# A change to a kernel

A Trainium2 kernel in Tile for eight cores. Each change is traced through the code before it is run; then its result is given, and at the end why.

## The inputs

From the reference program:

~~~python
kernel_name = 'mk_rec_standalone_d1_rec_r8_6b3016'
~~~

The reference program's inputs, by name, type and shape, before any split over the cores:

~~~text
r_x: bfloat16 [512, 40, 64]
L0_rec_Wq0: bfloat16 [128, 64]
L0_rec_Wk0: bfloat16 [128, 64]
L0_rec_Wv0: bfloat16 [128, 64]
L0_rec_Wr0: bfloat16 [128, 64]
L0_rec_lnw0: bfloat16 [128]
L0_rec_lnb0: bfloat16 [128]
L0_rec_Wq1: bfloat16 [128, 128]
L0_rec_Wk1: bfloat16 [128, 128]
L0_rec_Wv1: bfloat16 [128, 128]
L0_rec_Wr1: bfloat16 [128, 128]
L0_rec_lnw1: bfloat16 [128]
L0_rec_lnb1: bfloat16 [128]
L0_rec_Wq2: bfloat16 [128, 128]
L0_rec_Wk2: bfloat16 [128, 128]
L0_rec_Wv2: bfloat16 [128, 128]
L0_rec_Wr2: bfloat16 [128, 128]
L0_rec_lnw2: bfloat16 [128]
L0_rec_lnb2: bfloat16 [128]
L0_rec_Wf: bfloat16 [1, 5120]
L0_rec_bf: bfloat16 [1]
~~~

## The kernel

This version passes the check below. Parts that the changes do not touch are left out, as marked.

~~~python
import concourse.bass as bass
from concourse import mybir
FP = mybir.dt.float32
BF = mybir.dt.bfloat16
U32 = mybir.dt.uint32
AF = mybir.ActivationFunctionType
OP = mybir.AluOpType
ET = mybir.EngineType
P0 = "L0_rec_"
B, F, E = 64, 40, 64
CHUNKS = [4, 4, 4, 4, 4, 2]
FIRST = [sum(CHUNKS[:i]) for i in range(len(CHUNKS))]
NBLK = 22
EPS = 1e-5
def input_shard_spec():
    return {"r_x": (("core_a", "core_b", "hbm"), None, None)}
def kernel(tc, ins, outs):
# ... lines 18 to 20 left out
    xt = x[:, :, :].rearrange("b f i -> (b f) i")
    nchunk = len(CHUNKS)
    with (
# ... lines 24 to 26 left out
        tc.manual_schedule(engines={ET.PE, ET.DVE, ET.Activation, ET.Pool, ET.SP}),
    ):
        w0 = cp.tile([128, 4, E], BF, name="w0")
        wn = cp.tile([128, 2, 4, 128], BF, name="wn")
        lnrow = cp.tile([128, 128], BF, name="lnrow")
# ... lines 32 to 55 stand in the diff
        warm = cp.tile([128, 512], BF, name="warm")
        nc.vector.memset(warm[:].bitcast(U32), 0)
        identf = cp.tile([128, 128], FP, name="identf")
        nc.gpsimd.affine_select(
            out=identf[:], in_=onesf[:], pattern=[[1, 128]], compare_op=OP.is_equal,
            fill=0.0, base=0, channel_multiplier=-1,
        )
        banks = ps.tile([128, 8, 512], FP, name="banks")
        cur = []
        def bank(shape, dt=FP, i=0):
            v = banks[:, cur[i], :]
            if dt == BF:
                v = v.bitcast(BF)
            n = 1
            for d in shape[1:]:
                n *= d
            v = v[0 : shape[0], 0:n]
            if len(shape) == 3:
                v = v.rearrange("p (a b) -> p a b", b=shape[2])
# ... lines 75 to 81 stand in the diff
        mk0 = cp.tile([128, 3], FP, name="mk0")
# ... lines 83 to 91 stand in the diff
            vt.append(wp.tile([120, nb, 2, 65], BF, name=f"vt{c}"))
            ec.append(wp.tile([120, 2, nb * 40], BF, name=f"ec{c}"))
            Ex.append(wp.tile([120, 2 * n + 8], BF, name=f"Ex{c}"))
# ... lines 95 to 125 stand in the diff
        onesc = cp.tile([128, 1], BF, name="onesc")
# ... lines 127 to 149 stand in the diff
            nc.vector.memset(meanc[:], 1.0 / 128)
        lnf = cp.tile([128, 6], FP, name="lnf")
        lnb = cp.tile([128, 6], BF, name="lnb")
        def prep_ln_pe():
            pln = T["pln"] = bank([128, 128], BF)
            nc.tensor.transpose(pln[:], lnrow[:], ident[:])
        def prep_ln_ev():
            nc.vector.tensor_copy(out=lnf[:], in_=T["pln"][:, 0:6])
            nc.vector.tensor_copy(out=lnb[:], in_=T["pln"][:, 0:6])
        def prep_w_pe(l):
# ... lines 160 to 173 stand in the diff
            pb = T["pb", l] = bank([128, 2], FP)
            wr = T["wr", l]
            bcol = lnb[:, 2 * l - 1 : 2 * l]
            nc.tensor.matmul(pb[:, 0:1], wr[:, 0, :], bcol, start=True, stop=True)
            nc.tensor.matmul(pb[:, 1:2], wr[:, 2, :], bcol, start=True, stop=False)
            nc.tensor.matmul(pb[:, 1:2], wr[:, 3, :], bcol, start=False, stop=True)
        def prep_bias(l):
            nc.vector.tensor_scalar(out=W[l][1][:], in0=T["pb", l][:, 0:1], scalar1=0.125, scalar2=None, op0=OP.mult)
            nc.vector.tensor_copy(out=W[l][2][:], in_=T["pb", l][:, 1:2])
        def prep_f_pe():
# ... lines 184 to 196 stand in the diff
            nc.vector.tensor_copy(out=G[:], in_=T["pg"][:, 0:F])
            ks = cp.tile([1, 1], FP, name="ks")
            nc.vector.tensor_reduce(out=ks[:], in_=T["pg"][0:1, F : 2 * F], axis=mybir.AxisListType.X, op=OP.add)
            nb_ = cp.tile([1, 1], FP, name="nb_")
            nc.vector.tensor_scalar(out=nb_[:], in0=ks[:], scalar1=bfs[:], scalar2=-1.0, op0=OP.add, op1=OP.mult)
            W[3] = [G, nb_]
        Drs = cp.tile([120, NBLK], FP, name="Drs")
        RL = cp.tile([120, 3, 2 * NBLK], FP, name="RL")
        W = {
            l: [cp.tile([128, 4, 128], BF, name=f"WT{l}"), cp.tile([128, 1], FP, name=f"bq{l}"), cp.tile([128, 1], FP, name=f"br{l}")]
# ... lines 207 to 227 stand in the diff
            nc.tensor.matmul(pk[:], W[l][0][:, 1, :], hT[c][:, 0:n], start=True, stop=True)
# ... lines 229 to 237 stand in the diff
            else:
# ... lines 239 to 245 stand in the diff
            if eng == "Act":
                nc.scalar.activation(dst, s, AF.Identity)
            elif eng == "DVE":
                nc.vector.tensor_copy(out=dst, in_=s)
            else:
                nc.gpsimd.tensor_scalar(out=dst, in0=s, scalar1=1.0, scalar2=1.0, op0=OP.mult, op1=OP.mult)
        def A_v(eng, l, c):
            nb, bpb, bs, n, M = geo(c)
            dst = vt[c][0:bs, :, :, 0:64]
            s = T["pv", c][0:bs].rearrange("p n (h d) -> p n h d", h=2)
            if eng == "Act":
                nc.scalar.activation(dst, s, AF.Identity)
            else:
                nc.vector.tensor_copy(out=dst, in_=s)
        def B_pe(l, c):
# ... lines 261 to 266 stand in the diff
                        r = slice(64 * hh, 64 * hh + 64)
                        o = (i * bpb + b) * bs
                        nc.tensor.matmul(
                            S[hh][0:M, i * 40 : i * 40 + 40],
                            kx[c][r, o : o + M],
                            qT[c][r, i * bs + b * 40 : i * bs + b * 40 + 40],
                            start=(b == 0), stop=(b == bpb - 1),
                        )
        def B_exp(eng, l, c):
            nb, bpb, bs, n, M = geo(c)
            nc.scalar.activation(ec[c][:], T["S", c][0:bs, :, 0 : nb * 40], AF.Exp)
        def B_ex(b, eng, l, c):
            nb, bpb, bs, n, M = geo(c)
# ... lines 280 to 286 left out
        def C_pe(l, c):
            nb, bpb, bs, n, M = geo(c)
            if nb == 4:
                O = T["O", c] = banks[:, cur[0] : cur[0] + 2, 0 : nb * 65].rearrange("p h (n d) -> p h n d", d=65)
            else:
# ... lines 292 to 298 stand in the diff
        def rl_of(l, c):
            nb, bpb, bs, n, M = geo(c)
            return RL[:, l, 2 * FIRST[c] : 2 * FIRST[c] + 2 * nb].rearrange("p (h n) -> p h n", h=2)
        def C_rl(eng, l, c):
            nb, bpb, bs, n, M = geo(c)
            nc.vector.reciprocal(out=rl_of(l, c), in_=T["O", c][0:bs, :, :, 64])
        def C_tmp(eng, l, c):
            nb, bpb, bs, n, M = geo(c)
            nc.vector.tensor_tensor(
                out=tmp[c][:].rearrange("p n (h d) -> p h n d", h=2), in0=T["O", c][0:bs, :, :, 0:64],
                in1=rl_of(l, c).unsqueeze(3).broadcast_to([bs, 2, nb, 64]), op=OP.mult,
            )
# ... lines 311 to 323 stand in the diff
                if l == 0:
                    nc.vector.tensor_scalar(out=yT[c][:, 0:n], in0=T["py", c][:], scalar1=0.0, scalar2=None, op0=OP.max)
                else:
                    nc.vector.tensor_scalar(out=yT[c][:, 0:n], in0=T["py", c][:], scalar1=W[l][2][:], scalar2=0.0, op0=OP.add, op1=OP.max)
            elif l == 0:
                nc.scalar.activation(yT[c][:, 0:n], T["py", c][:], AF.Relu)
            else:
                nc.scalar.activation(yT[c][:, 0:n], T["py", c][:], AF.Relu, bias=W[l][2][:])
        def D_sq(eng, l, c):
            nb, bpb, bs, n, M = geo(c)
# ... lines 334 to 338 left out
        def D_yg(eng, l, c):
            nb, bpb, bs, n, M = geo(c)
# ... lines 341 to 346 left out
        def E_pe(l, c):
            nb, bpb, bs, n, M = geo(c)
            st = T["st", c] = bank([128, nb, 3], FP)
# ... lines 350 to 356 left out
        def E_m2(eng, l, c):
            nb, bpb, bs, n, M = geo(c)
            m2 = T["m2", c] = wp.tile([bs, nb], FP, tag=f"m2{c}", name=f"m2{l}_{c}")
            nc.scalar.activation(m2[:], T["st", c][0:bs, :, 0], AF.Square)
        def E_var(eng, l, c):
            nb, bpb, bs, n, M = geo(c)
            var = T["var", c] = wp.tile([bs, nb], FP, tag=f"var{c}", name=f"var{l}_{c}")
            nc.vector.tensor_tensor(out=var[:], in0=T["st", c][0:bs, :, 1], in1=T["m2", c][:], op=OP.subtract)
# ... lines 365 to 371 stand in the diff
            nc.scalar.activation(ln[:], T["ve", c][:], AF.Ln)
        def E_rs(eng, l, c):
            nb, bpb, bs, n, M = geo(c)
            r = T["rs", c] = wp.tile([bs, nb], FP if l == 2 else BF, tag=f"rs{c}_{l // 2}", name=f"rs{l}_{c}")
            nc.scalar.activation(r[:], T["ln", c][:], AF.Exp, scale=-0.5)
        def F_pbc(l, c):
            nb, bpb, bs, n, M = geo(c)
# ... lines 379 to 383 left out
                )
        def F_h(eng, l, c):
            nb, bpb, bs, n, M = geo(c)
            nc.vector.tensor_tensor(out=hT[c][:, 0:n], in0=yT[c][:, 0:n], in1=T["pbc", c][:], op=OP.mult)
# ... lines 388 to 394 stand in the diff
        flag = cp.tile([1, 1], mybir.dt.int32, name="flag")
        def guard_clamp(eng, l, n):
            e = nc.gpsimd if eng == "Pool" else nc.vector
            e.tensor_scalar(out=clam[:, l : l + n], in0=RL[:, l : l + n], scalar1=1e-30, scalar2=1e30, op0=OP.max, op1=OP.min)
        def guard_eq(eng, l, n):
# ... lines 400 to 404 left out
        def guard_pe():
            T["ok"] = bank([1, 2], FP)
            nc.tensor.matmul(T["ok"], onesf[0:120, 0:1], okc[:], start=True, stop=True)
        def guard_flag():
            s1 = cp.tile([1, 1], FP, name="oksum")
            nc.vector.tensor_reduce(out=s1[:], in_=T["ok"], axis=mybir.AxisListType.X, op=OP.add)
            nc.vector.tensor_scalar(out=flag[:], in0=s1[:], scalar1=120.0 * 6 * NBLK - 0.5, scalar2=None, op0=OP.is_lt)
        ops = []
        def op(fn, eng, deps=(), prio=0.0, alloc=None, frees=(), ready=0.0):
# ... lines 414 to 452 stand in the diff
            for c in range(nchunk):
                nb, bpb, bs, n, M = geo(c)
                P = l * nchunk + c
                k = n / 360
                u = (l, c)
                def S(fn):
                    return lambda fn=fn, l=l, c=c: fn(l, c)
                def V(fn):
                    return lambda e, fn=fn, l=l, c=c: fn(e, l, c)
                hin = X["h", l - 1, c]
                wd = WD[l]
                bias = 93 if l else 0
                aq = op(S(A_pq), {"PE": 20 + n * PEC}, [hin, *wd], P, "g")
# ... lines 466 to 474 stand in the diff
                be = op(V(B_exp), {"Act": 50 + nb * 80 * 0.84}, [bp], P, frees=[bp])
                bx = [
                    op(lambda e, l=l, c=c, b=b: B_ex(b, e, l, c), {"Pool": 230 + nb * 80 * 0.84, "DVE": 125 + nb * 80 * 0.27}, [be], P)
                    for b in range(bpb)
# ... lines 479 to 482 left out
                ct = op(V(C_tmp), {"DVE": 70 + nb * 128 * 1.04}, [cr], P, frees=[cp_])
                dp = op(S(D_pe), {"PE": 20 + 2 * n * PEC}, [ct], P, "g")
                dr = op(V(D_relu), {"Act": 50 + n * 0.84 + bias, "DVE": 65 + n * 1.04 + (60 if l else 0)}, [dp], P, frees=[dp])
                ds = op(V(D_sq), {"DVE": 68 + n * 0.52, "Act": 93 + n * 0.84, "Pool": 230 + n * 2.3}, [dr], P)
                dg = op(V(D_yg), {"DVE": 68 + n * 0.52, "Pool": 230 + n * 2.3}, [dr, *WD[3]], P) if l == 2 else None
# ... lines 488 to 501 stand in the diff
        g4 = op(lambda e: guard_eq(e, 2, 1), {"DVE": 115}, [g3], 3 * nchunk)
        g5 = op(lambda: guard_pe(), {"PE": 60}, [g2, g4], 3 * nchunk, "g")
        op(lambda e: guard_flag(), {"DVE": 130}, [g5], 3 * nchunk, frees=[g5])
        def schedule():
            slots = [0.0] * 8
            slot = {}
            free = {"PE": 0.0, "DVE": 0.0, "Act": 0.0, "Pool": 0.0}
            fin, start, where, ready = {}, {}, {}, {}
            left = [len(o["deps"]) for o in ops]
            users = [[] for _ in ops]
            for i, o in enumerate(ops):
                for d in o["deps"]:
# ... lines 514 to 520 stand in the diff
                    return min((max(slots[k], slots[k + 1]), k) for k in range(7))
                return min((slots[k], k) for k in range(8))
            for i in range(len(ops)):
                if left[i] == 0:
                    enter(i)
            while avail:
                best = None
                for i in avail:
                    o = ops[i]
                    r = ready[i]
                    if o["alloc"]:
# ... lines 532 to 538 stand in the diff
                st, _, i, e = best
                o = ops[i]
                avail.discard(i)
                start[i], where[i] = st, e
                fin[i] = st + o["eng"][e] * (1.6 if e == "PE" and st < 3400 else 1)
# ... lines 544 to 557 left out
        start, fin, where, slot = schedule()
# ... lines 559 to 567 left out
        def slow_path(mine):
            def sl(k, shape, dt=FP):
                cur[:] = [k]
                return bank(shape, dt)
            xb = cp.tile([F, 2, E], BF, name="s_x")
            hb = cp.tile([128, F], BF, name="s_h")
            qb = cp.tile([128, F], BF, name="s_q")
# ... lines 575 to 595 left out
            with tc.For_i(0, B, 1) as b:
                for d in range(2):
                    nc.sync.dma_start(out=xb[:, d, :], in_=x[bass.ds(b, 1), :, :].rearrange("b f i -> (b f) i"))
                px = sl(0, [128, F], BF)
                nc.tensor.transpose(px, xb[:].rearrange("p d i -> p (d i)"), ident[0:F, 0:F])
# ... lines 601 to 609 stand in the diff
                        pk = sl(2, [128, F])
# ... lines 611 to 617 stand in the diff
                        r = slice(64 * h, 64 * h + 64)
                        nc.tensor.matmul(banks[0:F, 4 + h, 0:F], qb[r, :], kb[r, :], start=True, stop=True)
                    S2 = banks[0:F, 4:6, 0:F]
                    nc.vector.tensor_reduce(out=mx[:], in_=S2, axis=mybir.AxisListType.X, op=OP.max)
                    nc.vector.tensor_tensor(out=Pe[:], in0=S2, in1=mx[:].unsqueeze(2).broadcast_to([F, 2, F]), op=OP.subtract)
# ... lines 623 to 625 left out
                    nc.vector.tensor_tensor(out=Pn[:], in0=Pe[:], in1=li[:].unsqueeze(2).broadcast_to([F, 2, F]), op=OP.mult)
                    pt = sl(6, [F, 2, F], BF)
                    for h in range(2):
                        nc.tensor.transpose(pt[:, h, :], Pn[:, h, :], ident[0:F, 0:F])
                    nc.vector.tensor_copy(out=Pt[:], in_=pt)
# ... lines 631 to 637 stand in the diff
                        nc.scalar.activation(yb[:], py, AF.Relu, bias=W[l][2][:])
                    nc.vector.tensor_tensor(out=y2[:], in0=yb[:], in1=yb[:], op=OP.mult)
                    st = sl(1, [F, 3])
                    nc.tensor.matmul(st[:, 0:1], yb[:], meanc[:], start=True, stop=True)
                    nc.tensor.matmul(st[:, 1:2], y2[:], meanc[:], start=True, stop=True)
# ... lines 643 to 651 left out
                    else:
                        nc.scalar.activation(rf[:], lg[:], AF.Exp, scale=-0.5)
                        nc.vector.tensor_tensor(out=yG[:], in0=yb[:], in1=W[3][0][:], op=OP.mult)
                        nc.tensor.matmul(st[:, 2:3], yG[:], onesc[:], start=True, stop=True)
                        nc.vector.tensor_tensor(out=dd[:], in0=st[:, 2:3], in1=rf[:], op=OP.mult)
                        pz1 = sl(2, [1, 1])
                        nc.tensor.matmul(pz1, onesf[0:F, 0:1], dd[:], start=True, stop=True)
                        nc.scalar.activation(e0[:], pz1, AF.Exp, scale=-1.0, bias=W[3][1][:])
# ... lines 660 to 679 stand in the diff
        every = cp.tile([1, 8, B], BF, name="every")
        with tc.collective(replica_groups=[list(range(8))], shared_outs=[every[:]], sems=1) as cc:
            (recv,) = cc.sems
            inc = cc.remote_dma_broadcast_einops(every[:], mine[:], remote_sem=recv, repeat="R p f -> S p R f")
            cc.wait_inc(recv, inc, acquire=[every[:]])
        nc.sync.dma_start(out=out[:, :].rearrange("n o -> o n"), in_=every[:].rearrange("p r f -> p (r f)"))
~~~

## The check

Each version is built for the chip and then run in the instruction-level simulator with its race detector on. The run must end, and the outputs must be finite and agree with the reference within bounds. A version can fail by a data race, a semaphore race, a deadlock, NaN or inf, wrong values, a read of memory that it has not written, or a refusal by the build. The simulator fills memory that was never written with NaN and refuses most reads of bytes that still belong to an earlier tile. Tile gives a tile its slot at its first write; tiles of one tag take their slots in the order in which the code first writes them, while other ready work may be reordered; a deadlock over slots is found when the kernel is built.

## Change 1, to the kernel above

~~~diff
--- before.py
+++ after.py
@@ -32,24 +32,30 @@
         wf = cp.tile([F, 128], BF, name="wf")
         bfs = cp.tile([1, 1], BF, name="bfs")
         xa = [wp.tile([120, nb, E], BF, name=f"xa{c}") for c, nb in enumerate(CHUNKS)]
-        rows = [(40 * (B - 3 * FIRST[c]) // nb if c == nchunk - 1 else 120) for c, nb in enumerate(CHUNKS)]
         nc.vector.memset(xa[-1][:].bitcast(U32), 0)
-        def xdma(eng, c):
-            nb = CHUNKS[c]
+        def xdma(c):
             t0 = FIRST[c] * 120
-            eng.dma_start(out=xa[c][0 : rows[c]], in_=xt[t0 : t0 + rows[c] * nb, :].rearrange("(p k) i -> p k i", k=nb))
-        xdma(nc.sync, 0)
+            full = min(CHUNKS[c], (B * F - t0) // 120)
+            nc.sync.dma_start(out=xa[c][:, 0:full, :], in_=xt[t0 : t0 + full * 120, :].rearrange("(k p) i -> p k i", p=120))
+            t0 += full * 120
+            if full < CHUNKS[c]:
+                nc.sync.dma_start(out=xa[c][0 : B * F - t0, full, :], in_=xt[t0 : B * F, :])
+        def wdma(l):
+            for i, n in enumerate("qkvr"):
+                nc.sync.dma_start(out=wn[:, l - 1, i, :], in_=ins[f"{P0}W{n}{l}"][:, :])
         nc.scalar.dma_start(out=w0[:, 0, :], in_=ins[f"{P0}Wq0"][:, :])
+        xdma(0)
         nc.scalar.dma_start(out=w0[:, 1, :], in_=ins[f"{P0}Wk0"][:, :])
         nc.sync.dma_start(out=w0[:, 2, :], in_=ins[f"{P0}Wv0"][:, :])
         nc.sync.dma_start(out=w0[:, 3, :], in_=ins[f"{P0}Wr0"][:, :])
-        for c in range(1, nchunk):
-            xdma(nc.sync, c)
-        for i, n in enumerate("qkvr"):
-            nc.sync.dma_start(out=wn[:, 0, i, :], in_=ins[f"{P0}W{n}1"][:, :])
-        XREADY = [2300 + (1130 + 565 * c if c else 0) for c in range(nchunk)]
-        WREADY = {1: 6000 + 565 * nchunk, 2: 12000 + 565 * nchunk}
-        LNREADY = 9500 + 565 * nchunk
+        xdma(1)
+        xdma(2)
+        wdma(1)
+        for c in range(3, nchunk):
+            xdma(c)
+        XREADY = [2400, 4100, 4700, 7600, 8200, 9300, 9900, 10500][: nchunk]
+        WREADY = {1: 7000, 2: 15500}
+        LNREADY = 13000
         nc.scalar.preload_act_table_set("natural_log_exp_and_others")
         onesf = cp.tile([128, 128], FP, name="onesf")
         nc.vector.memset(onesf[:], 1.0)
@@ -75,7 +81,7 @@
             elif len(shape) == 4:
                 v = v.rearrange("p (a b c) -> p a b c", b=shape[2], c=shape[3])
             return v
-        for i in range(5):
+        for i in range(4):
             nc.tensor.matmul(banks[:, 7, :], warm[:, 0:128], warm[:], start=True, stop=True)
         ident = cp.tile([128, 128], BF, name="ident")
         nc.vector.tensor_copy(out=ident[:], in_=identf[:])
@@ -83,9 +89,10 @@
         nc.gpsimd.affine_select(out=mk0[:], in_=onesf[:, 0:3], pattern=[[-40, 3]], compare_op=OP.is_ge, fill=0.0, base=0, channel_multiplier=1)
         mask = cp.tile([128, 3], FP, name="mask")
         nc.gpsimd.affine_select(out=mask[:], in_=mk0[:], pattern=[[40, 3]], compare_op=OP.is_ge, fill=0.0, base=39, channel_multiplier=-1)
-        kx, qT, hT, vt, ec, Ex, tmp, yT, sq = ([] for _ in range(9))
+        xh, kx, qT, hT, vt, ec, Ex, tmp, yT, sq = ([] for _ in range(10))
         for c, nb in enumerate(CHUNKS):
             n = nb * 120
+            xh.append(wp.tile([128, n // 2 + 8], BF, name=f"xh{c}"))
             kx.append(wp.tile([128, 3 * n + 8], BF, name=f"kx{c}"))
             qT.append(wp.tile([128, n], BF, name=f"qT{c}"))
             hT.append(wp.tile([128, n + 8], BF, name=f"hT{c}"))
@@ -95,31 +102,27 @@
             tmp.append(wp.tile([120, nb, 128], BF, name=f"tmp{c}"))
             yT.append(wp.tile([128, n + 8], BF, name=f"yT{c}"))
             sq.append(wp.tile([128, n + 8], BF, name=f"sq{c}"))
-        W0T = cp.tile([128, 2, 128], BF, name="W0T")
-        L0 = cp.tile([128, 128], BF, name="L0")
-        def init_chunk(c, eng):
-            eng.memset(kx[c][:].bitcast(U32), 0)
-            eng.memset(vt[c][:, :, :, 64:65], 1.0)
-        def init_small(c, eng):
+        L0 = cp.tile([128, 2, 128], BF, name="L0")
+        W0T = cp.tile([128, 2, 2, 128], BF, name="W0T")
+        def init_kx(c, eng, h):
+            n = CHUNKS[c] * 180
+            eng.memset(kx[c][:, h * n : h * n + n + 8].bitcast(U32), 0)
+        nc.vector.memset(L0[:].bitcast(U32), 0)
+        nc.vector.memset(W0T[:].bitcast(U32), 0)
+        for c in range(nchunk):
+            init_kx(c, nc.gpsimd, 0)
+            nc.gpsimd.memset(vt[c][:, :, :, 64:65], 1.0)
             n = CHUNKS[c] * 120
-            eng.memset(hT[c][:, n:].bitcast(U32), 0)
-            eng.memset(Ex[c][:, 2 * n :].bitcast(U32), 0)
-            eng.memset(yT[c][:, n:].bitcast(U32), 0)
-            eng.memset(sq[c][:, n:].bitcast(U32), 0)
-        nc.vector.memset(W0T[64:128].bitcast(U32), 0)
-        nc.vector.memset(L0[64:128].bitcast(U32), 0)
-        init_chunk(0, nc.gpsimd)
-        init_chunk(1, nc.gpsimd)
-        for c in range(nchunk):
-            init_small(c, nc.vector)
-        nc.gpsimd.memset(lnrow[:].bitcast(U32), 0)
-        for c in range(2, nchunk):
-            init_chunk(c, nc.gpsimd)
+            nc.vector.memset(xh[c][:, n // 2 :].bitcast(U32), 0)
+            nc.vector.memset(hT[c][:, n:].bitcast(U32), 0)
+            nc.vector.memset(Ex[c][:, 2 * n :].bitcast(U32), 0)
+            nc.vector.memset(yT[c][:, n:].bitcast(U32), 0)
+            nc.vector.memset(sq[c][:, n:].bitcast(U32), 0)
+        nc.vector.memset(lnrow[:].bitcast(U32), 0)
         for l in range(3):
             nc.sync.dma_start(out=lnrow[2 * l : 2 * l + 1, :], in_=ins[f"{P0}lnw{l}"][:].rearrange("(o d) -> o d", o=1))
             nc.sync.dma_start(out=lnrow[2 * l + 1 : 2 * l + 2, :], in_=ins[f"{P0}lnb{l}"][:].rearrange("(o d) -> o d", o=1))
-        for i, n in enumerate("qkvr"):
-            nc.sync.dma_start(out=wn[:, 1, i, :], in_=ins[f"{P0}W{n}2"][:, :])
+        wdma(2)
         nc.sync.dma_start(out=wf[:], in_=ins[f"{P0}Wf"][:, :].rearrange("o (f d) -> (o f) d", d=128))
         nc.sync.dma_start(out=bfs[:], in_=ins[f"{P0}bf"][:].rearrange("(o d) -> o d", o=1))
         cen = cp.tile([128, 128], BF, name="cen")
@@ -127,23 +130,29 @@
         meanc = cp.tile([128, 1], BF, name="meanc")
         T = {}
         def prep0_pl():
-            pl = T["pl"] = [bank([64, 64], FP, h) for h in range(2)]
+            pl = T["pl"] = banks[:, cur[0] : cur[0] + 2, 0:64]
             for h in range(2):
-                nc.tensor.matmul(pl[h], w0[64 * h : 64 * h + 64, 0, :], w0[64 * h : 64 * h + 64, 1, :], start=True, stop=True)
+                w = w0[64 * h : 64 * h + 64]
+                for t in range(2):
+                    nc.tensor.matmul(pl[64 * t : 64 * t + 64, h, :], w[:, 0, :], w[:, 1, :], start=True, stop=True)
         def cpy(eng, dst, src):
             if eng == "Act":
                 nc.scalar.activation(dst, src, AF.Identity)
             else:
                 nc.vector.tensor_copy(out=dst, in_=src)
         def prep0_pl_ev(eng):
-            for h in range(2):
-                cpy(eng, L0[0:64, 64 * h : 64 * h + 64], T["pl"][h])
+            for t in range(2):
+                r = slice(64 * t, 64 * t + 64)
+                cpy(eng, L0[r, :, r], T["pl"][r])
         def prep0_pw():
-            pt = T["pw0"] = bank([64, 2, 128], BF)
+            pt = T["pw0"] = bank([128, 2, 128], BF)
             for i in range(2):
-                nc.tensor.transpose(pt[:, i, :], w0[:, 2 + i, :], ident[:])
+                for t in range(2):
+                    nc.tensor.transpose(pt[64 * t : 64 * t + 64, i, :], w0[:, 2 + i, :], ident[:])
         def prep0_pw_ev(eng):
-            cpy(eng, W0T[0:64], T["pw0"][:])
+            for t in range(2):
+                r = slice(64 * t, 64 * t + 64)
+                cpy(eng, W0T[r, :, t, :], T["pw0"][r])
         def prep_const():
             nc.vector.tensor_scalar(out=cen[:], in0=identf[:], scalar1=-1.0 / 128, scalar2=None, op0=OP.add)
             nc.vector.memset(onesc[:], 1.0)
@@ -160,14 +169,15 @@
             pw = T["pw", l] = bank([128, 4, 128], BF)
             for i in range(4):
                 nc.tensor.transpose(pw[:, i, :], wn[:, l - 1, i, :], ident[:])
-        def prep_wl(l):
-            wl = T["wl", l] = cp.tile([128, 4, 128], BF, name=f"wl{l}")
-            nc.vector.tensor_scalar(out=wl[:], in0=T["pw", l][:], scalar1=lnf[:, 2 * l - 2 : 2 * l - 1], scalar2=None, op0=OP.mult)
-            wr = T["wr", l] = cp.tile([128, 4, 128], BF, name=f"wr{l}")
-            nc.vector.tensor_copy(out=wr[:], in_=T["pw", l][:])
+        cw = {l: cp.tile([128, 128], BF, name=f"cw{l}") for l in (1, 2, 3)}
+        def prep_cw(eng, l):
+            nc.gpsimd.tensor_scalar(out=cw[l][:], in0=cen[:], scalar1=lnf[:, 2 * l - 2 : 2 * l - 1], scalar2=1.0, op0=OP.mult, op1=OP.mult)
+        def prep_wr(eng, l):
+            T["wr", l] = cp.tile([128, 4, 128], BF, name=f"wr{l}")
+            cpy(eng, T["wr", l][:], T["pw", l])
         def prep_wc(l):
             pc = T["pc", l] = bank([128, 4, 128], FP)
-            nc.tensor.matmul(pc[:], cen[:], T["wl", l][:], start=True, stop=True)
+            nc.tensor.matmul(pc, cw[l][:], T["wr", l][:], start=True, stop=True)
         def prep_wt(eng, l):
             cpy(eng, W[l][0][:], T["pc", l][:])
         def prep_pb(l):
@@ -184,13 +194,11 @@
             pf = T["pf"] = bank([128, F], BF)
             nc.tensor.transpose(pf[:], wf[:], ident[0:F, 0:F])
         def prep_f_ev():
-            gl = T["gl"] = cp.tile([128, F], BF, name="gl")
-            nc.vector.tensor_scalar(out=gl[:], in0=T["pf"][:], scalar1=lnf[:, 4:5], scalar2=None, op0=OP.mult)
             wfT = T["wfT"] = cp.tile([128, F], BF, name="wfT")
             nc.vector.tensor_copy(out=wfT[:], in_=T["pf"][:])
         def prep_f_pg():
             pg = T["pg"] = bank([128, 2 * F], FP)
-            nc.tensor.matmul(pg[:, 0:F], cen[:], T["gl"][:], start=True, stop=True)
+            nc.tensor.matmul(pg[:, 0:F], cw[3][:], T["wfT"][:], start=True, stop=True)
             nc.tensor.matmul(pg[0:1, F : 2 * F], lnb[:, 5:6], T["wfT"][:], start=True, stop=True)
         def prep_f_G():
             G = cp.tile([128, F], BF, name="G")
@@ -207,21 +215,26 @@
             for l in (1, 2)
         }
         def xt_pe(c):
-            nb = CHUNKS[c]
-            px = T["px", c] = bank([128, nb, 120], BF)
-            for k in range(nb):
-                for d in range(2):
-                    nc.tensor.transpose(px[64 * d : 64 * d + 64, k, :], xa[c][:, k, :], ident[0:120, 0:120])
+            nh = CHUNKS[c] // 2
+            px = T["px", c] = bank([128, nh, 120], BF)
+            for i in range(nh):
+                nc.tensor.transpose(px[:, i, :], xa[c][:, 2 * i : 2 * i + 2, :].rearrange("p t i -> p (t i)"), ident[0:120, 0:120])
         def xt_ev(eng, c):
-            nb = CHUNKS[c]
-            cpy(eng, hT[c][:, 0 : 120 * nb].rearrange("q (p k) -> q k p", k=nb), T["px", c])
+            nh = CHUNKS[c] // 2
+            cpy(eng, xh[c][:, 0 : nh * 120].rearrange("p (i q) -> p i q", i=nh), T["px", c])
+        def zero_kx(eng, c):
+            init_kx(c, nc.gpsimd, 1)
         def geo(c):
             nb = CHUNKS[c]
             return nb, 3, 120, nb * 120, 128
         def A_pq(l, c):
             nb, bpb, bs, n, M = geo(c)
             pq = T["pq", c] = bank([128, n], FP)
-            nc.tensor.matmul(pq[:], L0[:] if l == 0 else W[l][0][:, 0, :], hT[c][:, 0:n], start=True, stop=True)
+            if l == 0:
+                for h in range(2):
+                    nc.tensor.matmul(pq[:, h * n // 2 : (h + 1) * n // 2], L0[:, h, :], xh[c][:, 0 : n // 2], start=True, stop=True)
+            else:
+                nc.tensor.matmul(pq[:], W[l][0][:, 0, :], hT[c][:, 0:n], start=True, stop=True)
         def A_pk(l, c):
             nb, bpb, bs, n, M = geo(c)
             pk = T["pk", c] = bank([128, n], FP)
@@ -229,9 +242,15 @@
         def A_pv(l, c):
             nb, bpb, bs, n, M = geo(c)
             pv = T["pv", c] = bank([128, nb, 128], FP)
-            wv = W0T[:, 0, :] if l == 0 else W[l][0][:, 2, :]
-            for i in range(nb):
-                nc.tensor.matmul(pv[0:M, i, :], hT[c][:, i * bs : i * bs + M], wv, start=True, stop=True)
+            if l == 0:
+                for i in range(nb // 2):
+                    nc.tensor.matmul(
+                        pv.rearrange("p (t i) d -> p i t d", t=2)[:, i], xh[c][:, i * bs : i * bs + M], W0T[:, 0, :, :],
+                        start=True, stop=True,
+                    )
+            else:
+                for i in range(nb):
+                    nc.tensor.matmul(pv[0:M, i, :], hT[c][:, i * bs : i * bs + M], W[l][0][:, 2, :], start=True, stop=True)
         def A_q(eng, l, c):
             if l == 0:
                 nc.scalar.activation(qT[c][:], T["pq", c][:], AF.Identity, scale=0.125)
@@ -239,7 +258,9 @@
                 nc.scalar.activation(qT[c][:], T["pq", c][:], AF.Identity, bias=W[l][1][:], scale=0.125)
         def A_k(eng, l, c):
             nb, bpb, bs, n, M = geo(c)
-            src = hT[c][:, 0:n] if l == 0 else T["pk", c][:]
+            if l == 0:
+                nb, n = nb // 2, n // 2
+            src = xh[c][:, 0:n] if l == 0 else T["pk", c][:]
             full = kx[c][:, 0 : nb * bpb * bs]
             dst = bass.AP(full.tensor, full.offset, [list(full.ap[0]), [360, nb], [160, 3], [1, 40]])
             s = src.rearrange("p (n b j) -> p n b j", b=3, j=40)
@@ -261,6 +282,20 @@
             nb, bpb, bs, n, M = geo(c)
             S = [bank([128, 512], FP, hh) for hh in range(2)]
             T["S", c] = banks[:, cur[0] : cur[0] + 2, :]
+            if l == 0:
+                nh = nb // 2
+                for i in range(nh):
+                    for b in range(bpb):
+                        for t in range(2):
+                            r = slice(64 * t, 64 * t + 64)
+                            o = (i * bpb + b) * bs
+                            nc.tensor.matmul(
+                                S[t][0:M, 0 : nb * 40].rearrange("p (h q) -> p h q", h=2)[:, :, i * 40 : i * 40 + 40],
+                                kx[c][r, o : o + M],
+                                qT[c][r, :].rearrange("p (h q) -> p h q", h=2)[:, :, i * bs + b * 40 : i * bs + b * 40 + 40],
+                                start=(b == 0), stop=(b == bpb - 1),
+                            )
+                return
             for i in range(nb):
                 for b in range(bpb):
                     for hh in range(2):
@@ -292,7 +327,7 @@
                 O = T["O", c] = bank([128, 2, nb, 65], FP)
             for hh in range(2):
                 for i in range(nb):
-                    m = hh * nb + i
+                    m = hh * nb + i if l else i // (nb // 2) * nb + hh * (nb // 2) + i % (nb // 2)
                     nc.tensor.matmul(
                         O[0:M, hh, i, :], Ex[c][:, m * bs : m * bs + M], vt[c][0:bs, i, hh, :], start=True, stop=True,
                     )
@@ -311,13 +346,19 @@
         def D_pe(l, c):
             nb, bpb, bs, n, M = geo(c)
             py = T["py", c] = bank([128, n], FP)
-            wr = W0T[:, 1, :] if l == 0 else W[l][0][:, 3, :]
             for i in range(nb):
                 nc.tensor.matmul(
                     py[:, i * bs : i * bs + bs], tmp[c][:, i, :], ident[0:bs, 0:bs],
                     start=(i == 0), stop=False, skip_group_check=True,
                 )
-            nc.tensor.matmul(py[:], wr, hT[c][:, 0:n], start=False, stop=True, skip_group_check=True)
+            if l == 0:
+                for t in range(2):
+                    nc.tensor.matmul(
+                        py[:, t * n // 2 : (t + 1) * n // 2], W0T[:, 1, t, :], xh[c][:, 0 : n // 2],
+                        start=False, stop=True, skip_group_check=True,
+                    )
+            else:
+                nc.tensor.matmul(py[:], W[l][0][:, 3, :], hT[c][:, 0:n], start=False, stop=True, skip_group_check=True)
         def D_relu(eng, l, c):
             nb, bpb, bs, n, M = geo(c)
             if eng == "DVE":
@@ -365,7 +406,8 @@
         def E_ve(eng, l, c):
             nb, bpb, bs, n, M = geo(c)
             ve = T["ve", c] = wp.tile([bs, nb], FP, tag=f"ve{c}", name=f"ve{l}_{c}")
-            nc.vector.tensor_scalar(out=ve[:], in0=T["var", c][:], scalar1=0.0, scalar2=EPS, op0=OP.max, op1=OP.add)
+            e = nc.gpsimd if eng == "Pool" else nc.vector
+            e.tensor_scalar(out=ve[:], in0=T["var", c][:], scalar1=0.0, scalar2=EPS, op0=OP.max, op1=OP.add)
         def E_ln(eng, l, c):
             nb, bpb, bs, n, M = geo(c)
             ln = T["ln", c] = wp.tile([bs, nb], FP, tag=f"ln{c}", name=f"ln{l}_{c}")
@@ -388,7 +430,38 @@
         def F_d(eng, l, c):
             nb, bpb, bs, n, M = geo(c)
             k0 = FIRST[c]
-            nc.vector.tensor_tensor(out=Drs[0:bs, k0 : k0 + nb], in0=T["st", c][0:bs, :, 2], in1=T["rs", c][:], op=OP.mult)
+            nc.vector.tensor_tensor(
+                out=Drs[:, k0 : k0 + nb].rearrange("p (i t) -> p t i", t=2),
+                in0=T["st", c][0:bs, :, 2].rearrange("p (t i) -> p t i", t=2),
+                in1=T["rs", c][:].rearrange("p (t i) -> p t i", t=2), op=OP.mult,
+            )
+        mine = cp.tile([1, B], BF, name="mine")
+        def zspan(c0, c1):
+            k0, k1 = FIRST[c0], FIRST[c1 - 1] + CHUNKS[c1 - 1]
+            return k0, k1, 3 * k0, min(3 * k1, B)
+        def z_dm(eng, c0, c1):
+            k0, k1, b0, b1 = zspan(c0, c1)
+            dm = T["dm", c0] = cp.tile([120, k1 - k0, 3], FP, name=f"dm{c0}")
+            nc.vector.tensor_tensor(
+                out=dm[:], in0=Drs[:, k0:k1].unsqueeze(2).broadcast_to([120, k1 - k0, 3]),
+                in1=mask[0:120, :].unsqueeze(1).broadcast_to([120, k1 - k0, 3]), op=OP.mult,
+            )
+        def z_pe(c0, c1):
+            k0, k1, b0, b1 = zspan(c0, c1)
+            T["pz", c0] = bank([1, 3 * (k1 - k0)], FP)
+            nc.tensor.matmul(T["pz", c0], onesf[0:120, 0:1], T["dm", c0][:].rearrange("p n b -> p (n b)"), start=True, stop=True)
+        def z_ex(eng, c0, c1):
+            k0, k1, b0, b1 = zspan(c0, c1)
+            T["ex", c0] = cp.tile([1, b1 - b0], FP, name=f"ex{c0}")
+            nc.scalar.activation(T["ex", c0][:], T["pz", c0][:, 0 : b1 - b0], AF.Exp, scale=-1.0, bias=W[3][1][:])
+        def z_e1(eng, c0, c1):
+            k0, k1, b0, b1 = zspan(c0, c1)
+            T["e1", c0] = cp.tile([1, b1 - b0], FP, name=f"e1{c0}")
+            nc.vector.tensor_scalar(out=T["e1", c0][:], in0=T["ex", c0][:], scalar1=1.0, scalar2=None, op0=OP.add)
+        def z_rc(eng, c0, c1):
+            k0, k1, b0, b1 = zspan(c0, c1)
+            with nc.allow_low_precision(reason="the output is bfloat16"):
+                nc.vector.reciprocal(out=mine[:, b0:b1], in_=T["e1", c0][:])
         clam = cp.tile([120, 3, 2 * NBLK], FP, name="clam")
         eqs = cp.tile([120, 3, 2 * NBLK], FP, name="eqs")
         okc = cp.tile([120, 2], FP, name="okc")
@@ -414,39 +487,44 @@
             ops.append(dict(fn=fn, eng=eng, deps=[d for d in deps if d is not None], tag=stage_name(fn), prio=prio + SHIFT.get(stage_name(fn), 0), alloc=alloc, frees=list(frees), ready=ready))
             return len(ops) - 1
         RLS = [[], [], []]
+        FD = []
+        ZSPANS = [(0, nchunk - 2), (nchunk - 2, nchunk)]
         PEC = 1 / 2.0
-        SHIFT = {"guard_clamp": -0.15, "prep_ln_pe": 0.99, "D_sq": 0.15, "prep_ln_ev": 1.87, "prep0_pl": 0.13, "E_ln": -2.11, "prep_wc": -5.8, "prep_wl": 0.05, "D_relu": -2.58, "prep_f_G": -3.33, "prep0_pl_ev": 1.47, "C_rl": 0.4, "C_pe": 0.68, "guard_pe": -0.93, "xt_ev": 0.5, "D_pe": 0.52, "guard_eq": 2.47, "E_var": 0.95, "F_h": 1.93, "B_ex": -0.03, "prep0_pw": -2.38, "prep_w_pe": 1.05, "prep_bias": 0.08, "prep_wt": -2.64, "guard_flag": 0.38, "F_pbc": -13.15, "E_rs": -1.78, "E_m2": -3.49, "B_pe": 0.15, "F_d": 14.24, "xt_pe": 0.17, "prep_const": 1.28, "D_yg": 1.19, "prep0_pw_ev": -0.22, "prep_pb": -0.82, "prep_f_pg": -2.49, "prep_f_pe": 0.82, "prep_f_ev": -2.99, "E_ve": 0.94, "A_v": 0.4, "B_exp": 0.17, "A_pq": -0.22, "C_tmp": -0.97, "A_k": 0.46, "A_pk": 0.28, "E_pe": -1.72, "A_pv": 0.27, "A_q": 0.17}
-        PEN = {"*": {"Act": 1.13, "DVE": 10.97, "Pool": -0.9}, "D_sq": {"Act": 0.51, "DVE": 1.17, "Pool": 1.23}, "D_yg": {"Act": -0.9, "DVE": 0.63, "Pool": 2.5}, "A_v": {"Act": 1.09, "DVE": 1.04, "Pool": 2.87}, "B_ex": {"Act": 6.98, "DVE": 0.99, "Pool": -0.31}, "prep_wt": {"Act": 4.19, "DVE": 5.19, "Pool": -0.9}, "xt_ev": {"Act": 1.34, "DVE": 1.48, "Pool": 4.16}, "prep0_pl_ev": {"Act": 1.16, "DVE": 10.75, "Pool": 8.25}, "A_k": {"Act": 0.4, "DVE": 0.78, "Pool": -0.9}, "prep0_pw_ev": {"Act": 4.94, "DVE": 3.94, "Pool": 0.45}, "D_relu": {"Act": 1.09, "DVE": 1.39, "Pool": 10.01}}
+        LATENCY = {"PE": 190}
+        SHIFT = {"A_k": 2.28, "A_pk": 1.1, "A_pq": 0.46, "A_pv": 44.86, "A_q": -2.65, "A_v": 0.25, "B_ex": 7.38, "B_pe": -2.89, "C_pe": -1.73, "C_rl": -15.87, "C_tmp": -4.17, "D_pe": 9.74, "D_relu": 0.8, "D_sq": -4.51, "D_yg": -1.86, "E_ln": -3.22, "E_m2": -7.62, "E_pe": -0.24, "E_rs": 0.18, "E_var": -4.62, "E_ve": 4.68, "F_d": 8.4, "F_h": -1.74, "F_pbc": 0.74, "guard_clamp": -2.76, "guard_eq": 1.35, "guard_flag": 0.4, "guard_pe": -1.69, "prep0_pl": 0.31, "prep0_pl_ev": -0.26, "prep0_pw": -2.92, "prep0_pw_ev": -1.65, "prep_bias": -4.9, "prep_const": -1.73, "prep_cw": 2.15, "prep_f_G": -0.93, "prep_f_ev": 1.55, "prep_f_pe": 0.2, "prep_f_pg": -2.32, "prep_ln_ev": 0.51, "prep_ln_pe": 4.17, "prep_pb": 12.07, "prep_w_pe": -1.44, "prep_wc": -1.44, "prep_wr": 1.25, "prep_wt": -2.11, "xt_ev": -0.79, "xt_pe": 6.06, "z_dm": 12.38, "z_e1": 7.13, "z_ex": 1.96, "z_pe": -0.24, "z_rc": -0.3, "zero_kx": -2.64}
+        PEN = {"*": {"Act": 11.42, "DVE": 3.37, "Pool": -0.9, "SP": 30.78}, "A_k": {"Act": 6.83, "DVE": 5.62, "SP": 1.98, "Pool": 35.41}, "A_v": {"Act": 2.55, "DVE": 2.56, "SP": 48.22, "Pool": 30.86}, "B_ex": {"Act": 47.96, "DVE": -0.1, "SP": 20.48, "Pool": -0.9}, "D_relu": {"Act": 2.34, "DVE": 16.4, "Pool": 39.02, "SP": 26.6}, "D_sq": {"Act": 20.26, "DVE": 9.46, "Pool": 31.61, "SP": 6.8}, "D_yg": {"Act": 9.81, "DVE": 12.12, "SP": 6.43, "Pool": 13.08}, "E_ve": {"Act": 25.71, "DVE": 2.91, "SP": 9.19, "Pool": 1.54}, "prep0_pl_ev": {"Act": 32.28, "DVE": 8.1, "SP": 32.75, "Pool": 0.59}, "prep0_pw_ev": {"Act": 6.18, "DVE": 48.21, "Pool": 16.38, "SP": 17.08}, "prep_wr": {"Act": 7.15, "DVE": 48.52, "Pool": 32.23, "SP": 2.04}, "prep_wt": {"Act": -0.9, "DVE": 10.11, "Pool": 11.9, "SP": 37.28}, "xt_ev": {"Act": 34.28, "DVE": 17.44, "Pool": -0.9, "SP": 9.06}}
         def stage_name(fn):
             names = [d.__name__ for d in fn.__defaults__ or () if callable(d)] + [
-                n for n in fn.__code__.co_names if n == "B_ex" or n.startswith(("xt_", "prep", "guard"))
+                n for n in fn.__code__.co_names + fn.__code__.co_freevars if n == "B_ex" or n.startswith(("xt_", "prep", "guard", "zero_"))
             ]
             return names[0] if names else ""
         X = {}
         for c in range(nchunk):
             nb, bpb, bs, n, M = geo(c)
-            X["xt", c] = op(lambda c=c: xt_pe(c), {"PE": 60 + n * PEC}, prio=c - 1.5, alloc="g", ready=XREADY[c])
-            X["h", -1, c] = op(lambda e, c=c: xt_ev(e, c), {"Act": 50 + n * 0.84, "DVE": 65 + n * 1.04}, [X["xt", c]], prio=c - 1.5, frees=[X["xt", c]])
+            X["xt", c] = op(lambda c=c: xt_pe(c), {"PE": 40 + n / 2 * PEC}, prio=c - 1.5, alloc="g", ready=XREADY[c])
+            X["h", -1, c] = op(lambda e, c=c: xt_ev(e, c), {"Act": 50 + n * 0.42, "DVE": 65 + n * 0.52}, [X["xt", c]], prio=c - 1.5, frees=[X["xt", c]])
+        KZ = [op(lambda e, c=c: zero_kx(e, c), {"Pool": 28 + CHUNKS[c] * 75}, prio=1.0 + c, ready=5000) for c in range(nchunk)]
         p0 = [op(lambda: prep0_pl(), {"PE": 150}, prio=-2, alloc="S", ready=3500)]
-        p0.append(op(lambda e: prep0_pl_ev(e), {"Act": 160, "DVE": 200}, [p0[0]], prio=-2, frees=[p0[0]]))
+        p0.append(op(lambda e: prep0_pl_ev(e), {"Act": 320, "DVE": 400}, [p0[0]], prio=-2, frees=[p0[0]]))
         p0.append(op(lambda: prep0_pw(), {"PE": 150}, prio=-2, alloc="g", ready=4000))
-        p0.append(op(lambda e: prep0_pw_ev(e), {"Act": 264, "DVE": 330}, [p0[2]], prio=-2, frees=[p0[2]]))
+        p0.append(op(lambda e: prep0_pw_ev(e), {"Act": 530, "DVE": 660}, [p0[2]], prio=-2, frees=[p0[2]]))
         WD = {0: ([p0[1], p0[3]])}
         c0 = op(lambda e: prep_const(), {"DVE": 640}, prio=1, ready=5000)
         ln0 = op(lambda: prep_ln_pe(), {"PE": 80}, prio=3, alloc="g", ready=LNREADY)
         ln1 = op(lambda e: prep_ln_ev(), {"DVE": 150}, [ln0], prio=3, frees=[ln0])
+        CW = {l: op(lambda e, l=l: prep_cw(e, l), {"Pool": 340}, [ln1, c0], prio=3) for l in (1, 2, 3)}
         for l in (1, 2):
             pp = 2.0 + 4 * (l - 1)
-            a0 = op(lambda l=l: prep_w_pe(l), {"PE": 4 * 64}, [ln1], prio=pp, alloc="g", ready=WREADY[l])
-            a1 = op(lambda e, l=l: prep_wl(l), {"DVE": 660}, [a0, ln1], prio=pp, frees=[a0])
-            a2 = op(lambda l=l: prep_wc(l), {"PE": 260}, [a1, c0], prio=pp, alloc="g")
+            a0 = op(lambda l=l: prep_w_pe(l), {"PE": 4 * 64}, prio=pp, alloc="g", ready=WREADY[l])
+            a1 = op(lambda e, l=l: prep_wr(e, l), {"DVE": 598, "Act": 480}, [a0], prio=pp, frees=[a0])
+            a2 = op(lambda l=l: prep_wc(l), {"PE": 260}, [a1, CW[l]], prio=pp, alloc="g")
             a3 = op(lambda e, l=l: prep_wt(e, l), {"DVE": 598, "Act": 480}, [a2], prio=pp, frees=[a2])
             a4 = op(lambda l=l: prep_pb(l), {"PE": 110}, [a1], prio=pp, alloc="g")
             a5 = op(lambda e, l=l: prep_bias(l), {"DVE": 140}, [a4], prio=pp, frees=[a4])
             WD[l] = [a3, a5]
         f0 = op(lambda: prep_f_pe(), {"PE": 50}, [ln1], prio=10, alloc="g", ready=LNREADY)
-        f1 = op(lambda e: prep_f_ev(), {"DVE": 230}, [f0], prio=10, frees=[f0])
-        f2 = op(lambda: prep_f_pg(), {"PE": 60}, [f1, c0], prio=10, alloc="g")
+        f1 = op(lambda e: prep_f_ev(), {"DVE": 110}, [f0], prio=10, frees=[f0])
+        f2 = op(lambda: prep_f_pg(), {"PE": 60}, [f1, CW[3]], prio=10, alloc="g")
         f3 = op(lambda e: prep_f_G(), {"DVE": 350}, [f2], prio=10, frees=[f2])
         WD[3] = [f3]
         for l in range(3):
@@ -466,9 +544,9 @@
                 eq = op(V(A_q), {"Act": 50 + n * 0.84 + bias}, [aq], P, frees=[aq])
                 if l:
                     ak = op(S(A_pk), {"PE": 20 + n * PEC}, [hin, *wd], P, "g")
-                    ek = op(V(A_k), {"Act": 50 + n * 0.84, "DVE": 65 + n * 1.04}, [ak], P, frees=[ak])
+                    ek = op(V(A_k), {"Act": 50 + n * 0.84, "DVE": 65 + n * 1.04}, [ak, KZ[c]], P, frees=[ak])
                 else:
-                    ek = op(V(A_k), {"Pool": 230 + n * 0.84, "DVE": 70 + n * 0.52}, [hin], P)
+                    ek = op(V(A_k), {"Pool": 230 + n * 0.42, "DVE": 70 + n * 0.26}, [hin], P)
                 av = op(S(A_pv), {"PE": 20 + nb * 128 * PEC}, [hin, *wd], P + 0.1, "g")
                 ev = op(V(A_v), {"Act": 50 + nb * 128 * 0.84, "DVE": 65 + nb * 128 * 1.04}, [av], P + 0.1, frees=[av])
                 bp = op(S(B_pe), {"PE": 20 + nb * bpb * 2 * 13}, [eq, ek], P, "S")
@@ -488,14 +566,21 @@
                 ep = op(S(E_pe), {"PE": 20 + nb * (3 if l == 2 else 2) * 27}, [dr, ds, dg], P, "g")
                 em = op(V(E_m2), {"Act": 53}, [ep], P)
                 ew = op(V(E_var), {"DVE": 72}, [em], P, frees=([ep] if l < 2 else []))
-                ee = op(V(E_ve), {"DVE": 70}, [ew], P)
+                ee = op(V(E_ve), {"DVE": 70, "Pool": 235}, [ew], P)
                 el = op(V(E_ln), {"Act": 96}, [ee], P)
                 er = op(V(E_rs), {"Act": 96}, [el], P)
                 if l < 2:
                     fp = op(S(F_pbc), {"PE": 20 + n * PEC}, [er], P, "g")
                     X["h", l, c] = op(V(F_h), {"DVE": 65 + n * 1.04}, [fp], P, frees=[fp])
                 else:
-                    op(V(F_d), {"DVE": 70}, [er], P, frees=[ep])
+                    FD.append(op(V(F_d), {"DVE": 75}, [er], P, frees=[ep]))
+        for a, b in ZSPANS:
+            k = CHUNKS[a] * (b - a)
+            zd = op(lambda e, fn=z_dm, a=a, b=b: fn(e, a, b), {"DVE": 70 + 3 * k}, FD[a:b] + WD[3], 3 * nchunk)
+            zp = op(lambda fn=z_pe, a=a, b=b: fn(a, b), {"PE": 100 + 3 * k}, [zd], 3 * nchunk, "g")
+            zx = op(lambda e, fn=z_ex, a=a, b=b: fn(e, a, b), {"Act": 145 + 2.5 * k}, [zp], 3 * nchunk, frees=[zp])
+            z1 = op(lambda e, fn=z_e1, a=a, b=b: fn(e, a, b), {"DVE": 65 + 3 * k}, [zx], 3 * nchunk)
+            op(lambda e, fn=z_rc, a=a, b=b: fn(e, a, b), {"DVE": 65 + 25 * k}, [z1], 3 * nchunk)
         g1 = op(lambda e: guard_clamp(e, 0, 2), {"Pool": 350}, RLS[0] + RLS[1], 2.5 * nchunk)
         g2 = op(lambda e: guard_eq(e, 0, 2), {"DVE": 160}, [g1], 2.5 * nchunk)
         g3 = op(lambda e: guard_clamp(e, 2, 1), {"DVE": 115}, RLS[2], 3 * nchunk)
@@ -514,7 +599,7 @@
                     users[d].append(i)
             avail = set()
             def enter(i):
-                ready[i] = max([ops[i]["ready"]] + [fin[d] + (190 if where[d] == "PE" else 130) for d in ops[i]["deps"]])
+                ready[i] = max([ops[i]["ready"]] + [fin[d] + LATENCY.get(where[d], 130) for d in ops[i]["deps"]])
                 avail.add(i)
             def pick(kind):
                 if kind == "S":
@@ -532,7 +617,7 @@
                         r = max(r, pick(o["alloc"])[0] + 130)
                         if r > 1e17:
                             continue
-                    _, e = min((max(r, free[e]) + d * (1 + PEN.get(o["tag"], PEN["*"]).get(e, 0)), e) for e, d in o["eng"].items())
+                    _, e = min((max(r, free[e]) + LATENCY.get(e, 0) + d * (1 + PEN.get(o["tag"], PEN["*"]).get(e, 0)), e) for e, d in o["eng"].items())
                     cand = (max(r, free[e]), o["prio"], i, e)
                     if best is None or cand < best:
                         best = cand
@@ -601,9 +686,15 @@
                 nc.vector.tensor_copy(out=hb[:], in_=px)
                 for l in range(3):
                     pq = sl(1, [128, F])
-                    nc.tensor.matmul(pq, L0[:] if l == 0 else W[l][0][:, 0, :], hb[:], start=True, stop=True)
                     if l == 0:
-                        nc.scalar.activation(qb[:], pq, AF.Identity, scale=0.125)
+                        pq = sl(1, [128, 2, F])
+                        for h in range(2):
+                            r = slice(64 * h, 64 * h + 64)
+                            nc.tensor.matmul(pq[:, h, :], L0[:, h, :], hb[:], start=True, stop=True)
+                            nc.scalar.activation(qb[r, :], pq[r, h, :], AF.Identity, scale=0.125)
+                    else:
+                        nc.tensor.matmul(pq, W[l][0][:, 0, :], hb[:], start=True, stop=True)
+                    if l == 0:
                         nc.vector.tensor_copy(out=kb[:], in_=hb[:])
                     else:
                         nc.scalar.activation(qb[:], pq, AF.Identity, bias=W[l][1][:], scale=0.125)
@@ -611,7 +702,7 @@
                         nc.tensor.matmul(pk, W[l][0][:, 1, :], hb[:], start=True, stop=True)
                         nc.vector.tensor_copy(out=kb[:], in_=pk)
                     pv = sl(3, [F, 128])
-                    nc.tensor.matmul(pv, hb[:], W0T[:, 0, :] if l == 0 else W[l][0][:, 2, :], start=True, stop=True)
+                    nc.tensor.matmul(pv, hb[:], W0T[:, 0, 0, :] if l == 0 else W[l][0][:, 2, :], start=True, stop=True)
                     for h in range(2):
                         nc.vector.tensor_copy(out=vz[:, h, 64 * h : 64 * h + 64], in_=pv[:, 64 * h : 64 * h + 64])
                     for h in range(2):
@@ -631,7 +722,7 @@
                     py = sl(7, [128, F])
                     for h in range(2):
                         nc.tensor.matmul(py, vz[:, h, :], Pt[:, h, :], start=(h == 0), stop=False)
-                    nc.tensor.matmul(py, W0T[:, 1, :] if l == 0 else W[l][0][:, 3, :], hb[:], start=False, stop=True)
+                    nc.tensor.matmul(py, W0T[:, 1, 0, :] if l == 0 else W[l][0][:, 3, :], hb[:], start=False, stop=True)
                     if l == 0:
                         nc.scalar.activation(yb[:], py, AF.Relu)
                     else:
@@ -660,20 +751,6 @@
                         nc.vector.tensor_scalar(out=e2[:], in0=e0[:], scalar1=1.0, scalar2=None, op0=OP.add)
                         with nc.allow_low_precision(reason="the output is bfloat16"):
                             nc.vector.reciprocal(out=mine[:, bass.ds(b, 1)], in_=e2[:])
-        dm = cp.tile([120, NBLK, 3], FP, name="dm")
-        nc.vector.tensor_tensor(
-            out=dm[:], in0=Drs[:].unsqueeze(2).broadcast_to([120, NBLK, 3]),
-            in1=mask[0:120, :].unsqueeze(1).broadcast_to([120, NBLK, 3]), op=OP.mult,
-        )
-        pz = banks[0:1, 0, 0 : NBLK * 3]
-        nc.tensor.matmul(pz[:], onesf[0:120, 0:1], dm[:].rearrange("p n b -> p (n b)"), start=True, stop=True)
-        ex = cp.tile([1, B], FP, name="ex")
-        nc.scalar.activation(ex[:], pz[:, 0:B], AF.Exp, scale=-1.0, bias=W[3][1][:])
-        e1 = cp.tile([1, B], FP, name="e1")
-        nc.vector.tensor_scalar(out=e1[:], in0=ex[:], scalar1=1.0, scalar2=None, op0=OP.add)
-        mine = cp.tile([1, B], BF, name="mine")
-        with nc.allow_low_precision(reason="the output is bfloat16"):
-            nc.vector.reciprocal(out=mine[:], in_=e1[:])
         bad = nc.values_load(flag[0:1, 0:1], min_val=0, max_val=1)
         with tc.If(bad > 0):
             slow_path(mine)
~~~

### Trace

1. Hunks in order.
   - Loads: `xa` goes from "(p k)" to "(k p)" rows; `wdma` and the ready times are new.
   - Warm-up: one matmul fewer.
   - New `xh` tiles; `kx` zeroed in halves; `L0` becomes [128,2,128] and `W0T` [128,2,2,128].
   - `prep0_*`: both partition halves are filled, with two banks for `pl`.
   - `prep_wl` is replaced by `prep_cw` on Pool and `prep_wr`; `gl` is dropped.
   - Layer 0 of A, B, C and D works on block pairs.
   - `F_d` permutes into `Drs`; the `z_*` ops replace the tail.
   - Op graph: new deps, SHIFT, PEN, LATENCY. Slow path: the new shapes.

2. Input loads. Chunk 0: `full = min(4, 2560//120) = 4`, so rows 0..479 become four blocks of 120. Chunk 4 starts at row 1920, again with 4 blocks. Last chunk: t0 = 2400, `full = min(2, 160//120) = 1`; then t0 = 2520 and 40 rows go to `xa[5][0:40, 1, :]`. The other 80 rows hold zeros from `nc.vector.memset(xa[-1]...)`, traced before the DMAs. All bytes are covered.

3. `xt_pe`: a [120, 128] view of blocks 2i and 2i+1 is transposed to [128, 120]. So `xh[64t+d, 120i+q]` is feature d of block 2i+t. Does the 128-wide read in `A_pv` overrun? With i = 1 it covers 120..247, and `xh` is 248 wide with its last 8 columns memset. Chunk 5: i = 0 reads 0..127 of 128. Within bounds.

4. `kx` halves. For nb = 4 a half is 720 columns: h = 0 zeroes 0..727, h = 1 zeroes 720..1447 of 1448. Layer 0 `B_pe` reads at most o = 5*120 = 600, up to column 727, inside the first memset. Layer 1 writes and reads the rest, and `[ak, KZ[c]]` puts `zero_kx` earlier in the order. Closed.

5. `prep0_pl`: h = 0 uses PE rows 0-63 and h = 1 rows 64-127. Do two row tiles share a bank? No: h selects `cur[0] + h`, and alloc "S" takes a pair. The two t matmuls write partitions 0-63 and 64-127 of one bank, which are column tiles. `L0[r, :, r]` takes [64,2,64] from `pl[r]`, and the off-diagonal parts are memset. `W0T[r, :, t, :]` takes [64,2,128]. Both match.

6. Layer 0 order. `A_pq` puts head h, pair i at columns 240h+120i, parity t on the partition half. `B_pe` writes bank t, columns 80h+40i, three b's accumulating. The start at i = 1 clears the bank's bits but not i = 0's finished data, as the Trainium skill's PSUM page says. `C_pe` with storage index s = t*2+i uses m = t*4 + hh*2 + i: for s = 3, hh = 1, m = 4+2+1 = 7, which agrees with `ec`. `A_pv` writes "(t i)" order, so `vt` agrees too.

7. `D_pe`: only i = 0 has start, so later columns overwrite; the two `xh` matmuls then add over columns 0..239 and 240..479. All have their bits set. `F_d` sends storage t*nh+i to block 2i+t, undoing the order. Numerically consistent.

8. Tail spans. (0,4): k 0..16, batches 0..47. (4,6): k 16..22, batches 48..63 of 66. `FD[a:b] + WD[3]` orders `z_dm` after `F_d`, and `W[3][1]` before `z_ex`. `mine` is complete before `slow_path(mine)`. Fine.

9. Weights algebra. Old: cenᵀ·(diag(lnw)·Wᵀ). New: (diag(lnw)·cen)ᵀ·Wᵀ, the same product. `prep_cw` runs on SBUF operands on Pool with a [128,1] scalar, and `CW` depends on `[ln1, c0]`. Legal and ordered.

10. What else used `ln1`? The old `a0` had deps `[ln1]`, so everything after it, `prep_pb` included, followed `prep_ln_ev`. Now `a0 = op(..., {"PE": 4 * 64}, prio=pp, ...)` has no deps, `a1` has `[a0]`, and `a4 = op(lambda l=l: prep_pb(l), ..., [a1], ...)` is unchanged. Yet `prep_pb` reads `bcol = lnb[:, 2 * l - 1 : 2 * l]`, whose only printed writer is `prep_ln_ev`. The edge is gone from the list scheduler's graph.

11. Can ready times stand in for it? `WREADY[1]` = 7000 and `LNREADY = 13000`. `ln0` cannot start before 13000, and `ln1` comes at least its PE time plus 190 later. `a0` for l = 1 has priority 2 - 1.44 = 0.56 and can go soon after 7000. `a1` has priority 3.25 and goes to Act by its penalties, behind some layer 0 work. `prep_pb(1)` is then available, with priority 2 + 12.07 = 14.07.

12. Could 14.07 hold it past 13000? The scheduler takes the smallest (start, priority), so any PE gap with a free slot admits it. `A_pv` has SHIFT 44.86: every layer 0 `A_pv` ranks behind `prep_pb`, and both need one "g" slot. Chunks 3, 4 and 5 arrive at 7600, 8200 and 9300, so their `A_pv` ops fall in this stretch. If one runs after `a1`, `prep_pb(1)` would already have been chosen, barring an unequal start. Layer 1 work cannot fill the PE, since `a2` waits for `CW[1]` and so for `ln1`. Placement before 13000 is therefore very likely.

13. Consequence. With the engines under `manual_schedule`, the trace order follows the list schedule; the loop that emits it is left out. A `prep_pb(1)` traced ahead of `prep_ln_ev` has no earlier write of `lnb` to depend on. Automatic semaphores order accesses by traced order and would make the later copy wait for the matmul, not the reverse. The matmul would read `lnb` before anything wrote it.

14. Remaining places. For l = 2, `WREADY` 15500 is later than `LNREADY`, so its order is probably right. `f0` keeps `[ln1]`. The slow path uses `W0T[:, 0, 0, :]`, whose rows 64-127 are zero, and head h's rows of `pq`; consistent. SBUF growth is a few KiB against the removed `wl` and `gl`. `stage_name` now searches `co_freevars`, which only affects tags.

15. Weighing. The layout changes close with exact indices. The open fault is the lost edge from `ln1` to `prep_pb`, leaving a read of `lnb` before its first write. It depends on the computed schedule, whose times favour the early placement. The forecast is a read of unwritten memory; a pass remains possible if PE or slot pressure delays `prep_pb(1)` past 13000.

Verdict before the run: it reads memory that it has not written, or goes out of bounds (chance of passing: 35 in 100).

### Result

The version read memory that it had not written, or went out of bounds.

~~~text
concourse.bass_interp.WorkerFailure: Worker process crashed during simulation: 1 (exit code 1), 2 (exit code 1), 3 (exit code 1), 4 (exit code 1), 5 (exit code 1), 6 (exit code 1), 7 (exit code 1), 8 (exit code 1)
Worker 1 raised RuntimeError: Attempt to read data for sbuf tensor lnb_273 (id: 89) accessed memory that's uninitialized
(The other workers' errors are in this exception's `raised`, and on stderr.)
~~~

## Trying a fix

Steps 10 to 13 found this fault: `lnb_273` in the message is the tile `lnb`, which `prep_pb(1)` reads through `bcol` while only `prep_ln_ev` writes it. A repair must restore the lost edge, so `a4` gets `[a1, ln1]`; `a0` and `a1` need no `lnf` or `lnb` and stay early.

~~~diff
--- before.py
+++ after.py
@@ -520,5 +520,5 @@
             a2 = op(lambda l=l: prep_wc(l), {"PE": 260}, [a1, CW[l]], prio=pp, alloc="g")
             a3 = op(lambda e, l=l: prep_wt(e, l), {"DVE": 598, "Act": 480}, [a2], prio=pp, frees=[a2])
-            a4 = op(lambda l=l: prep_pb(l), {"PE": 110}, [a1], prio=pp, alloc="g")
+            a4 = op(lambda l=l: prep_pb(l), {"PE": 110}, [a1, ln1], prio=pp, alloc="g")
             a5 = op(lambda e, l=l: prep_bias(l), {"DVE": 140}, [a4], prio=pp, frees=[a4])
             WD[l] = [a3, a5]
~~~

With `ln1` among the deps of `a4`, the list schedule places `prep_ln_ev` before `prep_pb` for both layers, so `lnb` is written before `bcol` is read. `prep_cw` and `prep_f_pg` already follow `ln1`. The edge adds no tile and closes no cycle, since `ln1` waits only for `ln0`. The remaining risk is a second fault behind the first, in the new layer 0 layout or the left-out lines, whose indices the trace found consistent. Chance of passing: 80 in 100.

The patched version passed the check.

The pass confirms that the missing edge from `ln1` to `a4` was the fault; the patched version was not run on a chip. The patch cures it and gives up only the unsafe early placement of `prep_pb`. The message names neither the reader nor the layer, so `prep_pb(1)` was an inference; the pass bears out `prep_pb` as the reader, but the patch covers both layers and does not tell which of them read too early. That the schedule's order is also the emitted order rests on the left-out loop. The printed lines show no other place to mend.

## Why change 1 failed

The deciding rule: of what this list scheduler weighs, only `deps` guarantees that one op follows another (ready times, priorities and slots merely shift it), and a read traced before its first write gets no wait on it. The rule comes from `enter` and from Tile's use of traced order. Before the change, `ln1` stood in the deps of both `a0` and `a1`, and either one alone made `prep_pb` follow it through `a1`; the change dropped both. A chip would be harmed too: the bias matmul would take stale SBUF bytes, giving a wrong `bq1` and `br1` (not run).

The trace in hindsight. The forecast named the right kind of failure. Steps 10 and 13 decided it, and they hold; step 13 rests on the emitting loop, which is left out. Steps 11 and 12 estimate the placement without running the schedule: how long `a1` waits on Act, the PE gaps and the free slots are judgement. The failing run shows that some read of `lnb` came too early, and the pass of the patched version, which changes only the deps of `prep_pb`, bears out that reader. The patched version keeps the layouts of steps 2 to 9. One clause of step 14 is false: `stage_name` does not only affect tags, since `op` adds `SHIFT.get(stage_name(fn), 0)` to the priority and `PEN` is looked up by the tag. The `co_freevars` search can therefore move the schedule itself.

To carry over. When an op in a hand-built dependency graph loses a dep, list every later op that reached that producer only through it, and check what each one reads against its remaining deps.
